# A change to a kernel

A Trainium2 kernel in raw Bass. Each change is traced through the code before it is run; then its result is given, and at the end why.

## The inputs

From the reference program:

~~~python
kernel_name = 'mk_cond_seq_d2_seqx_r4_060ba0'
~~~

The reference program's inputs, by name, type and shape:

~~~text
x: float32 [4, 512, 256]
cond_2048: float32 [4, 512]
mask_BxS_ff1: float32 [4, 512]
mask_BxS_ik0: int32 [4, 512]
L0_cond_norm_w: float32 [256]
L0_cond_norm_b: float32 [256]
L0_cond_q_w: float32 [256, 256]
L0_cond_q_b: float32 [256]
L0_cond_k_w: float32 [256, 256]
L0_cond_k_b: float32 [256]
L0_cond_v_w: float32 [256, 256]
L0_cond_v_b: float32 [256]
L0_cond_emb_w: float32 [512, 512]
L0_cond_emb_b: float32 [512]
L0_cond_sb_norm_w: float32 [256]
L0_cond_sb_norm_b: float32 [256]
L0_cond_out_w: float32 [256, 256]
L0_cond_out_b: float32 [256]
L1_cond_norm_scale: float32 [256]
L1_cond_norm_bias: float32 [256]
L1_cond_Wq: float32 [256, 256]
L1_cond_bq: float32 [256]
L1_cond_Wk: float32 [256, 256]
L1_cond_bk: float32 [256]
L1_cond_Wv: float32 [256, 256]
L1_cond_bv: float32 [256]
L1_cond_film_emb_W: float32 [512, 512]
L1_cond_film_emb_b: float32 [512]
L1_cond_film_norm_scale: float32 [256]
L1_cond_film_norm_bias: float32 [256]
L1_cond_film_out_W: float32 [256, 256]
L1_cond_film_out_b: float32 [256]
~~~

## The kernel

This version passes the check below. Parts that the changes do not touch are left out, as marked.

~~~python
import concourse.bass as bass
from concourse import mybir
from contextlib import ExitStack
F32 = mybir.dt.float32
F32R = mybir.dt.float32r
BF16 = mybir.dt.bfloat16
I32 = mybir.dt.int32
ALU = mybir.AluOpType
ACT = mybir.ActivationFunctionType
AX = mybir.AxisListType
P = 128
LN_EPS = 1e-5
MASK_PENALTY = 1e6
HIDDEN_KEY = -1e30
RSQRT_GUESS = 1597463007.0
NEWTON_STEPS = 3
ROW_MASK = 64
ROW_MAX = 96
ROWS_SCORE = 96
ROWS_SHIFTED = 98
PLACES = {
    0: [[], [("v", 0)], [("ln_next", 0)], [("v", 1), ("ye", 3)]],
# ... lines 23 to 38 left out
NEXT = ("zt", "qk", "ln_next", "z_next")
OWN = ("v", "c", "ye", "yt")
PREPARE = ("w_late", "film_rows", "film_turn", "bias_rows", "bias_turn")
NO_PRODUCT = ("w_late", "ye", "hi_a", "hi_c", "k1e", "k1n", "ln_a", "ln_b", "ln_c", "ln_next", "z_a", "z_b", "z_c", "z_next", "softmax_q")
WITH_PRODUCT = [piece for k in range(16) for place in PLACES[k] for piece in place if piece[0] not in NO_PRODUCT]
BANK = {piece: i % 2 for i, piece in enumerate(WITH_PRODUCT)}
def film_seq_kernel(nc, x, cond_2048, mask_BxS_ff1, mask_BxS_ik0,
# ... lines 46 to 49 left out
    B, T, D = x.shape
    E = cond_2048.shape[1]
    H, DH = 16, 16
    TT = T // P
    KC = D // P
    EC = E // P
    HG = 4
    G = H // HG
    PV_PLACE = 2
    M_HEAD = 32
    LEAD = 6
    assert T == 512 and D == H * DH == 256 and B == 4 and 2 * D == E
    ctx = ExitStack()
    with ctx:
        def sb(name, shape, dt=F32, scope=ctx):
            return scope.enter_context(nc.sbuf_tensor(name, shape, dt))
        def sem(name):
            return ctx.enter_context(nc.semaphore(name))
# ... lines 68 to 84 left out
        x_in = sb("x_in", [P, TT, D])
# ... lines 86 to 99 left out
        yt_sb = sb("yt_sb", [P, T])
# ... lines 101 to 108 left out
        ln = {n: dict(stats=sb(f"stats_{n}", [P, TT, 6]), sum=sb(f"sum_{n}", [P, TT, 2]),
                      diff=sb(f"diff_{n}", [P, TT]), mean=sb(f"mean_{n}", [P, TT]),
                      var=sb(f"var_{n}", [P, TT]), nhalf=sb(f"nhalf_{n}", [P, TT]), y=sb(f"rstd_{n}", [P, TT]),
                      t=sb(f"newton_{n}", [P, TT])) for n in ("next", "last")}
        s_ps, m_ps, y_ps, w_ps = [
            [ctx.enter_context(nc.psum_tensor(f"{name}_ps{i}", [P, T], F32)) for i in range(count)]
            for name, count in (("s", 2), ("m", 3), ("y", 1), ("w", 2))]
        M_COUNT = H * TT
        M_BANK = [i % 3 for i in range(M_COUNT - 1)] + [1]
        M_AGO = [next(a for a in range(1, M_COUNT) if M_BANK[i - a] == M_BANK[i]) for i in range(M_COUNT)]
        VW = DH + 1
# ... lines 120 to 127 left out
        PER = {}
        def batch_sem(name, per):
            s = sem(name)
            PER[name] = per
            return s
        def at(name, b, n):
            return PER[name] * b + n
        S = {name: batch_sem(name, per) for name, per in dict(
# ... lines 136 to 179 left out
        yk = sb("yk", [P, TT, D])
        zn = sb("zn", [P, TT, D])
        x_res = sb("x_res", [P, TT, D])
        film_u = sb("film_u", [P, T])
        at_hi = sb("at_hi", [P, KC, T], F32R)
        at_lo = sb("at_lo", [P, KC, T], F32R)
        q1 = sb("q1_sb", [P, TT, D])
        v1 = sb("v1_sb", [P, TT, D])
        k1 = sb("k1_sb", [P, KC, T])
        film_h = k1
# ... lines 190 to 192 left out
        EB = 16
        CD = 24
        MC = 40
        fcols = cols[:, FW0:FW0 + 8].rearrange("p (l w c) -> p l w c", l=2, w=2)
        def scale_col(w, c):
            n = NW0 if w in (Q0, K0, V0) else NW1
            return cols[:, n + c:n + c + 1]
        def raw(w, c):
            return wperm[:, w, c, :] if w in (Q0, K0) else wraw[:, w, c, :] if w == V0 else wraw_late[:, w - K1, c, :]
        def tiles(ap):
            return ap.rearrange("(t p) d -> p t d", p=P)
        def regroup(ap):
            return ap.rearrange("p (g h d) -> p g d h", g=G, h=HG)
        FILM_STEPS = 11
        block = ctx.enter_context(nc.Block())
        def batch_of(name, n, b, first, last):
            if name in PREPARE:
                return b if first else None
            if name in NEXT or (name == "c" and n == 0):
                return None if last else b + 1
            if name in OWN and not (name in ("ye", "yt") and n == G - 1):
                return b
            return None if first else b - 1
        def pieces(k, place, b, first, last):
            for name, n in PLACES[k][place]:
                bb = batch_of(name, n, b, first, last)
                if bb is not None:
                    yield name, n, bb
        LAST_ONLY = [(name, n) for k in range(H) for place in PLACES[k] for name, n in place
                     if name not in NEXT + OWN + PREPARE or (name in ("ye", "yt") and n == G - 1)]
        def batches(eng, step, prepared, tail):
            for k in range(H):
                step(0, k, True, False)
            prepared()
            with eng.Fori(1, B - 1) as b:
                for k in range(H):
                    step(b, k, False, False)
            for k in range(H):
                step(B - 1, k, False, True)
            tail(B - 1)
        @block.sync
        def _(sp):
            def words(ap):
                return ap.bitcast(F32)
            for i, v in enumerate((norm_w0, norm_b0, norm_w1, norm_b1)):
                sp.dma_start(nrows[KC * i:KC * i + KC, :], v.rearrange("(c p) -> c p", p=P)).then_inc(norm_in, 16)
            row = 0
            for v, n in ((film_w0, KC), (film_b0, KC), (film_w1, KC), (film_b1, KC), (emb_b0, EC), (emb_b1, EC)):
                sp.dma_start(vrows[row:row + n, :], v.rearrange("(c p) -> c p", p=P)).then_inc(vec_in, 16)
                row += n
            sp.dma_start(vrows[CD - 8:CD - 8 + B * EC, :], cond_2048.rearrange("b (k p) -> (b k) p", p=P)).then_inc(vec_in, 16)
            sp.dma_start(vrows[MC - 8:MC - 8 + B * TT, :], mask_BxS_ff1.rearrange("b (t p) -> (b t) p", p=P)).then_inc(vec_in, 16)
            sp.dma_start(hrows_i[:, :], mask_BxS_ik0.rearrange("b (t p) -> (b t) p", p=P)).then_inc(vec_in, 16)
            sp.dma_start(wraw[:, V0, :, :], v_w0.rearrange("(c p) n -> p c n", p=P)).then_inc(wv_in, 16)
            for i, w in enumerate((k_w1, q_w1, v_w1, out_w0, out_w1)):
                sp.dma_start(wraw_late[:, i, :, :], w.rearrange("(c p) n -> p c n", p=P)).then_inc(w_late_in, 16)
            for i, w in enumerate((emb_w0, emb_w1)):
                sp.dma_start(embw[:, i, :, :], w.rearrange("(c p) n -> p c n", p=P)).then_inc(emb_in, 16)
            for i, v in enumerate((out_b0, out_b1)):
                sp.dma_start(outb[:, i, :], v.rearrange("(a n) -> a n", a=1).broadcast_to([P, D])).then_inc(outb_in, 16)
            def fill_group(b, g):
                mc, part = g // 2, slice(64 * (g % 2), 64 * (g % 2) + 64)
                for stack, i, order in ((qs[g], 0, (qk_hi, qk_hi, qk_lo, qk_lo)),
                                        (ks[g], 1, (qk_hi, qk_lo, qk_hi, qk_lo))):
                    for r, src in enumerate(order):
                        sp.dma_start(words(stack[DH * r:DH * r + DH, :, :]), words(src[part, i, mc, :]))\
                          .then_inc(fill[g], 16)
                for r, src in enumerate((mrow_hi, mrow_lo)):
                    sp.dma_start(words(ks[g][ROW_MASK + r:ROW_MASK + r + 1, :, :]),
                                 words(src[:, :]).unsqueeze(1).broadcast_to([1, HG, T])).then_inc(fill[g], 16)
            def shift_rows(b, g):
                sp.wait_ge(S["c_lo"], at("c_lo", b, g + 1))
                for r, src in enumerate((crow_hi, crow_lo)):
                    dst = qs[g][ROW_MAX + r:ROW_MAX + r + 1, :, :]
                    sp.dma_start(words(dst).rearrange("a h (t p) -> a (h t) p", p=P), words(src[:, :]))\
                      .then_inc(c_in[g % 2], 16)
            def step(b, k, first, last):
                if k in (0, 5, 9, 13) and not (last and k > 0):
                    h = k + LEAD
                    sp.wait_ge(S["m_red"], at("m_red", b, TT * h + 1))
                    if first and k == 0:
                        sp.wait_ge(stack_set, 12)
                    fill_group(*{0: (b, 3), 5: (b + 1, 0), 9: (b + 1, 1), 13: (b + 1, 2)}[k])
                if k in (2, 6, 10):
                    shift_rows(b, (k + 2) // 4)
                if not last and k == 14:
                    shift_rows(b + 1, 0)
            sp.wait_ge(S["mrow_lo"], 1)
            for g in range(3):
                sp.wait_ge(stack_set, 3 * g + 3)
                sp.wait_ge(S["qk_lo"], 2 * (g // 2) + 2)
                fill_group(0, g)
            shift_rows(0, 0)
            def tail(b):
                sp.wait_ge(S["stored"], at("stored", b + 1, 16))
            batches(sp, step, lambda: None, tail)
        def newton(pool, which, name, b):
            t = ln[which]
            s, done = S[name], 0
            def after(ins):
                nonlocal done
                done += 1
                ins.then_inc(s, 1)
                pool.wait_ge(s, at(name, b, done))
            for _ in range(NEWTON_STEPS):
                after(pool.tensor_tensor(t["t"][:, :], t["y"][:, :], t["y"][:, :], ALU.mult))
                after(pool.tensor_tensor(t["t"][:, :], t["t"][:, :], t["nhalf"][:, :], ALU.mult))
                after(pool.tensor_tensor(t["t"][:, :], t["t"][:, :], three_halves[:, :], ALU.add))
                after(pool.tensor_tensor(t["y"][:, :], t["y"][:, :], t["t"][:, :], ALU.mult))
        NEWTON = 4 * NEWTON_STEPS
        STATS = TT + 8
        LN_OF = {"next": ("next", x_in, x_in), "a": ("last", y0, zn), "b": ("last", x_res, zn),
                 "c": ("last", yk, zn)}
        @block.gpsimd
        def _(pool):
# ... lines 308 to 310 left out
                               base=0, pattern=[[-1, P]], channel_multiplier=1).then_inc(ident_set, 1)
            for i, v in enumerate((q_b0, k_b0, v_b0)):
                pool.dma_start(brow[:, i, :], v.rearrange("(a n) -> a n", a=1)).then_inc(bias_in, 16)
            def piece(name, n, b):
                if name.startswith("ln_"):
                    which = name[3:]
                    pool.wait_ge(S[f"bn_{which}"], at(f"bn_{which}", b, STATS))
                    newton(pool, LN_OF[which][0], f"newton_{which}", b)
                    if which == "a":
                        pool.wait_ge(S["res_in"], at("res_in", b, 16))
                        if isinstance(b, int) and b == 0:
                            pool.wait_ge(outb_in, 32)
                        pool.tensor_tensor(x_res[:, :, :], x_res[:, :, :],
                                           outb[:, 0:1, :].broadcast_to([P, TT, D]), ALU.add)\
                            .then_inc(S["res_b"], 1)
                if name == "z_b":
                    pool.wait_ge(S["z_b"], at("z_b", b, 4))
                    pool.tensor_tensor(x_res[:, :, :], x_res[:, :, :],
                                       outb[:, 1:2, :].broadcast_to([P, TT, D]), ALU.add)\
                        .then_inc(S["res_c"], 1)
                if name in ("hi_a", "hi_c"):
                    f = "f" + name[-1]
                    pool.wait_ge(S[f + "_hi"], at(f + "_hi", b, n + 1))
                    pool.tensor_tensor(at_lo[:, n, :], film_h[:, n, :], at_hi[:, n, :].bitcast(F32),
                                       ALU.subtract).then_inc(S[f + "_lo"], 1)
            def step(b, k, first, last):
                for place in range(4):
                    for name, n, bb in pieces(k, place, b, first, last):
                        piece(name, n, bb)
            def tail(b):
                for name, n in LAST_ONLY:
                    piece(name, n, b)
            def stack_rows(g):
                for i, (rows, value) in enumerate(((qs[g][ROW_MASK:ROW_MAX, :, :], 1.0),
                                                   (ks[g][ROW_MASK:ROW_MAX, :, :], 0.0),
                                                   (ks[g][ROW_MAX:ROWS_SHIFTED, :, :], 1.0))):
                    pool.memset(rows.bitcast(F32), value).then_inc(stack_set, 1)
                    pool.wait_ge(stack_set, 3 * g + i + 1)
# ... lines 349 to 371 left out
        def _(act):
            act.dma_start(x_in[:, :, :], tiles(x[0])).then_inc(S["x_in"], 16)
            for i, w in enumerate((q_w0, k_w0)):
                act.dma_start(wraw[:, i, :, :], w.rearrange("(c p) n -> p c n", p=P)).then_inc(wqk_in, 16)
            act.dma_start(mrow[:, :], mask_BxS_ff1[0:1, :]).then_inc(S["mrow_in"], 16)
            def weight_hi(w):
                for c in range(KC):
                    if w in (O0, O1):
                        act.activation(wh[:, w, c, :], raw(w, c), ACT.Copy).then_inc(w_hi_set, 1)
                    else:
                        act.activation(wh[:, w, c, :], raw(w, c), ACT.Copy, scale=scale_col(w, c)).then_inc(w_hi_set, 1)
            act.wait_ge(cols_set, 1)
            for w in (Q0, K0):
                act.wait_ge(perm_set, w + 1)
                weight_hi(w)
            def piece(name, n, b):
                if name not in NO_PRODUCT:
                    w_now = w_ps[BANK[name, n]]
                if name == "zt":
                    if n == 0 and not (isinstance(b, int) and b == 0):
                        act.wait_ge(S["v_mm"], at("v_mm", b - 1, 2))
# ... lines 393 to 412 left out
                elif name in ("film_a", "film_c"):
                    f, layer = "f" + name[-1], 0 if name == "film_a" else 1
                    act.wait_ge(S[f + "_mm"], at(f + "_mm", b, n + 1))
                    if n == 0 and layer == 0:
                        act.wait_ge(S["film_now"], at("film_now", b, 2))
                    if n == 1:
                        act.wait_ge(S[f + "_h"], at(f + "_h", b, 1))
                    for which, func, dst in (("_u", ACT.Identity, film_u[:, :]), ("_t", ACT.Tanh, film_h[:, n, :])):
                        act.activation(dst, w_now[:, :], func, scale=film_now[:, layer, 0, n:n + 1],
                                       bias=film_now[:, layer, 1, n:n + 1]).then_inc(S[f + which], 1)
                elif name in ("hi_a", "hi_c"):
                    f = "f" + name[-1]
                    act.wait_ge(S[f + "_h"], at(f + "_h", b, n + 1))
                    act.activation(at_hi[:, n, :], film_h[:, n, :], ACT.Copy).then_inc(S[f + "_hi"], 1)
                elif name == "z1t":
                    act.wait_ge(S["z1_mm"], at("z1_mm", b, n + 1))
                    act.activation(at_hi[:, n, :], w_now[:, :], ACT.Copy).then_inc(S["z1_hi"], 1)
                elif name == "w_late":
                    act.wait_ge(w_late_in, 80)
# ... lines 432 to 457 left out
            def load_batch(b):
                if not isinstance(b, int) or b > 0:
                    act.wait_ge(S["zt_mm"], at("zt_mm", b - 1, 2))
                act.dma_start(x_in[:, :, :], tiles(x[b])).then_inc(S["x_in"], 16)
            def load_mask(b):
                if not isinstance(b, int) or b > 0:
                    act.wait_ge(fill[G - 1], 160 * b)
                act.dma_start(mrow[:, :], mask_BxS_ff1[bass.ds(b, 1), :]).then_inc(S["mrow_in"], 16)
            def load_last(b):
                act.wait_ge(S["stored"], at("stored", b, 16))
                act.dma_start(x_res[:, :, :], tiles(x[b])).then_inc(S["res_in"], 16)
                act.dma_start(hide[:, :].bitcast(I32), mask_BxS_ik0[bass.ds(b, 1), :].broadcast_to([P, T])).then_inc(S["hide_in"], 16)
            def store(b):
                act.wait_ge(S["oc_set"], at("oc_set", b, 2))
                act.dma_start(tiles(out[b]), x_res[:, :, :]).then_inc(S["stored"], 16)
            def exponentials(b, k, j):
                act.wait_ge(S["s_mm"], at("s_mm", b, HG * k + j + 1))
                if not (isinstance(b, int) and H * b + k < 2):
                    act.wait_ge(S["pv"], at("pv", b, HG * (k - 2) + j + 1))
                act.activation(probs[:, k % 2, j, :], s_ps[j % 2][:, :], ACT.Exp).then_inc(S["exp"], 1)
            def step(b, k, first, last):
                if k == 0:
                    if not last:
                        load_batch(b + 1)
                if k == 1 and not first:
                    load_last(b - 1)
                if k == 2 and not last:
                    load_mask(b + 1)
                for place in range(4):
                    exponentials(b, k, place)
                    for name, n, bb in pieces(k, place, b, first, last):
                        piece(name, n, bb)
                if k == H - 1 and not first:
                    store(b - 1)
            def tail(b):
                load_last(b)
                for name, n in LAST_ONLY:
                    piece(name, n, b)
                store(b)
            piece("zt", 0, 0)
            piece("zt", 1, 0)
# ... lines 499 to 503 left out
            act.wait_ge(cols_set, 2)
            act.activation(cond_t[:, :], cols[:, CD:CD + B * EC], ACT.Tanh, scale=0.5).then_inc(cond_set, 1)
            def prepared():
                act.wait_ge(w_lo_set, 16)
                act.wait_ge(film_set, FILM_STEPS)
                act.wait_ge(bias_set, 10)
                act.sem_inc(S["stored"], 16)
            batches(act, step, prepared, tail)
        @block.vector
        def _(dve):
            nm = nc.vector
            def statistics(which, b, wait):
                scratch, src, _ = LN_OF[which]
                t = ln[scratch]
                s, name, done = S[f"bn_{which}"], f"bn_{which}", 0
                def then(ins):
                    nonlocal done
                    done += 1
                    ins.then_inc(s, 1)
                def settled():
                    dve.wait_ge(s, at(name, b, done))
                wait()
                for i in range(TT):
                    then(dve.bn_stats(t["stats"][:, i, :], src[:, i, :]))
                settled()
                even, odd = t["stats"][:, :, 1:3], t["stats"][:, :, 4:6]
                then(dve.tensor_tensor(t["sum"][:, :, :], even, odd, ALU.add))
                then(dve.tensor_tensor(t["diff"][:, :], even[:, :, 0], odd[:, :, 0], ALU.subtract))
                settled()
                then(dve.tensor_scalar(t["mean"][:, :], t["sum"][:, :, 0], 0.5, None, ALU.mult))
                then(dve.tensor_scalar(t["var"][:, :], t["sum"][:, :, 1], 1.0 / D, LN_EPS, ALU.mult, ALU.add))
                then(dve.scalar_tensor_tensor(t["diff"][:, :], t["diff"][:, :], 0.25, t["diff"][:, :],
                                              ALU.mult, ALU.mult))
                settled()
                then(dve.tensor_tensor(t["var"][:, :], t["var"][:, :], t["diff"][:, :], ALU.add))
                settled()
                then(dve.tensor_scalar(t["nhalf"][:, :], t["var"][:, :], -0.5, None, ALU.mult))
                then(dve.tensor_scalar(t["y"][:, :].bitcast(I32), t["var"][:, :].bitcast(I32), -0.5,
                                       RSQRT_GUESS, ALU.mult, ALU.add))
            def normalise(which, b):
                scratch, src, dst = LN_OF[which]
                t = ln[scratch]
                dve.wait_ge(S[f"newton_{which}"], at(f"newton_{which}", b, NEWTON))
                for i in range(TT):
                    dve.tensor_scalar(dst[:, i, :], src[:, i, :], t["mean"][:, i:i + 1], t["y"][:, i:i + 1],
                                      ALU.subtract, ALU.mult).then_inc(S[f"z_{which}"], 1)
            dve.memset(three_halves[:, :], 1.5).then_inc(ones_set, 1)
            dve.memset(ones_row[:, :].bitcast(F32), 1.0).then_inc(ones_set, 1)
            statistics("next", 0, lambda: dve.wait_ge(S["x_in"], 16))
            dve.wait_ge(cols_mm, 1)
            dve.tensor_copy(cols[:, 0:8], y_ps[0][:, 0:8]).then_inc(cols_set, 1)
            dve.wait_ge(wqk_in, 32)
# ... lines 556 to 564 left out
            def weight_lo(w):
                dve.wait_ge(w_hi_set, 2 * w + 2)
                for c in range(KC):
                    if w in (O0, O1):
                        dve.tensor_tensor(wl[:, w, c, :], raw(w, c), wh[:, w, c, :].bitcast(F32), ALU.subtract)\
                           .then_inc(w_lo_set, 1)
                    else:
                        dve.scalar_tensor_tensor(wl[:, w, c, :], raw(w, c), scale_col(w, c),
                                                 wh[:, w, c, :].bitcast(F32), ALU.mult, ALU.subtract)\
                           .then_inc(w_lo_set, 1)
            def split_bias(dst, rows, ps, done):
                dve.tensor_tensor(rows, ps, rows, ALU.add).then_inc(bias_set, 1)
                dve.wait_ge(bias_set, done + 1)
                dve.tensor_copy(bias_hi[:, dst], rows).then_inc(bias_set, 1)
                dve.wait_ge(bias_set, done + 2)
                dve.tensor_tensor(bias_lo[:, dst], rows, bias_hi[:, dst].bitcast(F32), ALU.subtract)\
                   .then_inc(bias_set, 1)
            weight_lo(Q0)
            weight_lo(K0)
            def piece(name, n, b):
                if name not in NO_PRODUCT:
                    w_now = w_ps[BANK[name, n]]
                if name.startswith("ln_"):
                    which = name[3:]
                    ready = {"next": lambda: dve.wait_ge(S["x_in"], at("x_in", b, 16)),
                             "a": lambda: dve.wait_ge(S["y_set"], at("y_set", b, G)),
                             "b": lambda: dve.wait_ge(S["oa_set"], at("oa_set", b, 2)),
                             "c": lambda: dve.wait_ge(S["y1_set"], at("y1_set", b, 4))}[which]
                    statistics(which, b, ready)
                elif name in ("z_a", "z_b", "z_c", "z_next"):
                    normalise(name[2:], b)
                    if name == "z_a":
                        dve.tensor_copy(film_now[:, :, 0, :].unsqueeze(3), film_s[:, :, :, bass.ds(b, 1)]).then_inc(S["film_now"], 1)
# ... lines 598 to 614 left out
                elif name == "c":
# ... lines 616 to 621 left out
                    dve.tensor_tensor(crow_lo[:, :], w_now[0:HG * TT, 0:P], crow_hi[:, :].bitcast(F32),
                                      ALU.subtract).then_inc(S["c_lo"], 1)
                elif name == "yt":
                    dve.wait_ge(S["yt_mm"], at("yt_mm", b, n + 1))
# ... lines 626 to 630 left out
                    dve.tensor_tensor(dst, heads[:, :, :, 0:DH],
                                      recip[:, :].rearrange("p (t h) -> p t h", h=HG).unsqueeze(3)
                                      .broadcast_to([P, TT, HG, DH]), ALU.mult).then_inc(S["y_set"], 1)
                elif name in ("film_a", "film_c"):
                    f = "f" + name[-1]
                    dve.wait_ge(S[f + "_t"], at(f + "_t", b, n + 1))
                    dve.scalar_tensor_tensor(film_h[:, n, :], film_h[:, n, :], 1.0, film_u[:, :],
                                             ALU.add, ALU.mult).then_inc(S[f + "_h"], 1)
                elif name == "out_a":
                    dve.wait_ge(S["oa_mm"], at("oa_mm", b, n + 1))
                    dve.wait_ge(S["res_b"], at("res_b", b, 1))
                    xr = x_res[:, 2 * n:2 * n + 2, :].rearrange("p t d -> p (t d)")
                    dve.tensor_tensor(xr, w_now[:, :], xr, ALU.add).then_inc(S["oa_set"], 1)
                elif name == "z1t":
                    dve.wait_ge(S["z1_hi"], at("z1_hi", b, n + 1))
                    dve.tensor_tensor(at_lo[:, n, :], w_now[:, :], at_hi[:, n, :].bitcast(F32), ALU.subtract)\
                       .then_inc(S["z1_lo"], 1)
                elif name == "k1":
                    dve.wait_ge(S["k1_mm"], at("k1_mm", b, n + 1))
                    dve.wait_ge(S["hide_set"], at("hide_set", b, 1))
                    dve.scalar_tensor_tensor(k1[:, n, :], w_now[:, :], bias_cols[:, 4 + n:5 + n], hide[:, :],
                                             ALU.add, ALU.add).then_inc(S["k1_b"], 1)
                    dve.wait_ge(S["k1_b"], at("k1_b", b, n + 1))
                    dve.tensor_reduce(k1max[:, n:n + 1], k1[:, n, :], AX.X, ALU.max, negate=True)\
# ... lines 655 to 730 left out
            def mask_row(b):
                dve.wait_ge(S["mrow_in"], at("mrow_in", b, 16))
                dve.tensor_scalar(mrow[:, :], mrow[:, :], -1.0, MASK_PENALTY, ALU.add, ALU.mult)\
                   .then_inc(S["mrow_shift"], 1)
                dve.wait_ge(S["mrow_shift"], at("mrow_shift", b, 1))
                dve.tensor_copy(mrow_hi[:, :], mrow[:, :]).then_inc(S["mrow_hi"], 1)
                dve.wait_ge(S["mrow_hi"], at("mrow_hi", b, 1))
                dve.tensor_tensor(mrow_lo[:, :], mrow[:, :], mrow_hi[:, :].bitcast(F32), ALU.subtract)\
                   .then_inc(S["mrow_lo"], 1)
            def mask_cols(b):
                dve.wait_ge(cols_set, 3)
                if not (isinstance(b, int) and b == 0):
                    dve.wait_ge(S["v_set"], at("v_set", b - 1, 4))
                dve.tensor_copy(mcol_now[:, :], cols[:, bass.ds(b * TT + MC, TT)]).then_inc(S["mcol"], 1)
            def maximum(b, h, t):
                g, j = h // HG, h % HG
                if j == 0 and t == 0 and not (isinstance(b, int) and G * b + g < 2):
                    dve.wait_ge(S["c_mm"], at("c_mm", b, g - 1))
                dve.wait_ge(S["m_mm"], at("m_mm", b, TT * h + t + 1))
                dve.tensor_reduce(negmax[:, g % 2, TT * j + t:TT * j + t + 1], m_ps[M_BANK[TT * h + t]][:, :], AX.X,
                                  ALU.max, negate=True).then_inc(S["m_red"], 1)
            def step(b, k, first, last):
                for place in range(TT):
                    if not (last and k + LEAD >= H):
                        maximum(b + (k + LEAD) // H, (k + LEAD) % H, place)
                    before = (k, place - 1) if place > 0 else (k - 1, TT - 1)
                    if before[0] >= 0:
                        for name, n, bb in pieces(*before, b, first, last):
                            piece(name, n, bb)
            def full_step(b, k, first, last):
                if k == 0:
                    mask_cols(b)
                step(b, k, first, last)
                if k == 3 and not last:
                    mask_row(b + 1)
            def tail(b):
                for name, n in LAST_ONLY:
                    piece(name, n, b)
            dve.wait_ge(bias_mm, 1)
            dve.wait_ge(perm_set, 4)
            bp = bperm[:, :, :].rearrange("a w d -> a (w d)")
            dve.tensor_tensor(bp, m_ps[0][0:1, :], bp, ALU.add).then_inc(bias_set, 1)
            piece("zt", 0, 0)
            piece("zt", 1, 0)
            dve.wait_ge(bias_mm, 2)
            dve.tensor_copy(bias_cols[:, 0:4], m_ps[1][:, 0:4]).then_inc(bias_set, 1)
            mask_row(0)
            for n in range(4):
                piece("qk", n, 0)
            dve.wait_ge(vec_in, 16 * 9)
            dve.tensor_scalar(hrows[:, :], hrows_i[:, :], 1.0, None, ALU.is_equal).then_inc(hid_rows, 1)
            dve.wait_ge(bias_mm, 3)
            split_bias(slice(0, D), brow[:, 2, :], s_ps[0][0:1, 0:D], 2)
# ... lines 784 to 788 left out
            dve.wait_ge(cond_set, 1)
            dve.tensor_scalar(cond_h[:, :], cols[:, CD:CD + B * EC], 0.5, None, ALU.mult).then_inc(cond_set, 1)
            dve.wait_ge(cond_set, 2)
            dve.scalar_tensor_tensor(cond_s[:, :], cond_t[:, :], 1.0, cond_h[:, :], ALU.add, ALU.mult)\
# ... lines 793 to 798 left out
            def prepared():
                dve.wait_ge(bias_mm, 6)
                dve.wait_ge(film_mm, 3)
            batches(dve, full_step, prepared, tail)
        @block.tensor
        def _(pe):
            free = [None, None]
            def split_product(dst, lhs, rhs, extra=None, stop_all=True):
                terms = [(a, c, b2) for c in range(KC) for a, b2 in ((0, 0), (0, 1), (1, 0))]
                for i, (a, c, b2) in enumerate(terms):
                    ins = pe.matmul(dst, lhs[a](c), rhs[b2](c), start=(i == 0),
                                    stop=(i == len(terms) - 1 and extra is None))
                if extra is not None:
                    for i, row in enumerate((bias_hi, bias_lo)):
                        ins = pe.matmul(dst, ones_row[:, :], row[:, extra], start=False, stop=(i == 1))
                return ins
            def shift_product(dst, nb, w_of):
                for c in range(KC):
                    ins = pe.matmul(dst, cols[:, nb + c:nb + c + 1], w_of(c), start=(c == 0), stop=(c == KC - 1))
                ins.then_inc(bias_mm, 1)
            def weights(w, cols_of=slice(0, D)):
                return [lambda c: wh[:, w, c, cols_of], lambda c: wl[:, w, c, cols_of]]
            def tokens(hi, lo, t=None):
                s = slice(0, T) if t is None else slice(P * t, P * t + P)
                return [lambda c: hi[:, c, s], lambda c: lo[:, c, s]]
            def turn(dst, src, c, blocks_of):
                for t in range(TT):
                    ins = pe.transpose(dst[:, P * t:P * t + P], blocks_of(src, t, c), ident[:, :])
                return ins
            token_block = lambda src, t, c: src[:, t, P * c:P * c + P]
            feature_block = lambda src, t, c: src[:, c, P * t:P * t + P]
            def piece(name, n, b):
                if name in NO_PRODUCT:
                    return
                bank = BANK[name, n]
                w_now = w_ps[bank]
                if free[bank] is not None:
                    pe.wait_ge(*free[bank])
                def give(reader, b, n):
                    free[bank] = (S[reader], at(reader, b, n))
                if name == "zt":
                    if n == 0:
                        pe.wait_ge(S["z_next"], at("z_next", b, 4))
                    turn(w_now, x_in, n, token_block).then_inc(S["zt_mm"], 1)
                    give("zt_lo", b, n + 1)
                elif name == "qk":
# ... lines 845 to 851 left out
                elif name == "v":
# ... lines 853 to 855 left out
                    for t in (2 * n, 2 * n + 1):
                        ins = split_product(w_now[:, D * (t % 2):D * (t % 2) + D], tokens(zt_hi, zt_lo, t),
                                            weights(V0), extra=slice(0, D))
                    ins.then_inc(S["v_mm"], 1)
                    give("v_set", b, 2 * n + 2)
                elif name == "c":
                    pe.wait_ge(S["m_red"], at("m_red", b, 16 * n + 16))
                    pe.transpose(w_now[0:HG * TT, 0:P], negmax[:, n % 2, :], ident[:, :]).then_inc(S["c_mm"], 1)
                    give("c_lo", b, n + 1)
                elif name in ("film_a", "film_c"):
                    f = "f" + name[-1]
                    if n == 0:
                        z = "z_" + name[-1]
                        pe.wait_ge(S[z], at(z, b, 4))
                    turn(w_now, zn, n, token_block).then_inc(S[f + "_mm"], 1)
                    give(f + "_t", b, n + 1)
                elif name in ("out_a", "out_c"):
                    f, o, w = "f" + name[-1], "o" + name[-1], O0 if name == "out_a" else O1
                    if n == 0:
                        pe.wait_ge(S[f + "_hi"], at(f + "_hi", b, 2))
                        pe.wait_ge(S[f + "_lo"], at(f + "_lo", b, 2))
                    for t in (2 * n, 2 * n + 1):
                        ins = split_product(w_now[:, D * (t % 2):D * (t % 2) + D], tokens(at_hi, at_lo, t),
                                            weights(w))
                    ins.then_inc(S[o + "_mm"], 1)
                    give(o + "_set", b, n + 1)
                elif name == "z1t":
                    if n == 0:
                        pe.wait_ge(S["z_b"], at("z_b", b, 4))
                    turn(w_now, zn, n, token_block).then_inc(S["z1_mm"], 1)
                    give("z1_lo", b, n + 1)
                elif name == "k1":
                    if n == 0:
                        pe.wait_ge(S["z1_hi"], at("z1_hi", b, 2))
                        pe.wait_ge(S["z1_lo"], at("z1_lo", b, 2))
                    split_product(w_now[:, :], weights(K1, slice(P * n, P * n + P)),
                                  tokens(at_hi, at_lo)).then_inc(S["k1_mm"], 1)
                    give("k1_b", b, n + 1)
                elif name == "qv":
# ... lines 895 to 898 left out
                elif name == "k1t":
                    pe.wait_ge(S["k1_n"], at("k1_n", b, n + 1))
                    turn(w_now, k1, n, feature_block).then_inc(S["kt_mm"], 1)
                    give("kt_set", b, n + 1)
                elif name == "q1t":
                    pe.wait_ge(S["q1_exp"], at("q1_exp", b, 1))
                    turn(w_now, q1, n, token_block).then_inc(S["qt_mm"], 1)
                    give("qt_set", b, n + 1)
                elif name == "attn":
# ... lines 908 to 958 left out
            def maxima_scores(b, h, t):
                g, j = h // HG, h % HG
                if t == 0 and j == 0:
                    pe.wait_ge(fill[h // HG], 160 * (b + 1))
                i = TT * h + t
                if not (isinstance(b, int) and M_COUNT * b + i < M_AGO[i]):
                    pe.wait_ge(S["m_red"], at("m_red", b, i - M_AGO[i] + 1))
                pe.matmul(m_ps[M_BANK[TT * h + t]][:, :], qs[g][0:ROWS_SCORE, j, P * t:P * t + P],
                          ks[g][0:ROWS_SCORE, j, :], start=True, stop=True).then_inc(S["m_mm"], 1)
            def scores(b, k, j):
                g, c = k // TT, k % TT
                if c == 0 and j == 0:
                    pe.wait_ge(c_in[g % 2], 32 * (2 * b + g // 2 + 1))
                if not (isinstance(b, int) and 64 * b + HG * k + j < 2):
                    pe.wait_ge(S["exp"], at("exp", b, HG * k + j - 1))
                pe.matmul(s_ps[j % 2][:, :], ks[g][0:ROWS_SHIFTED, j, P * c:P * c + P],
                          qs[g][0:ROWS_SHIFTED, j, :], start=True, stop=True).then_inc(S["s_mm"], 1)
            def products(b, k):
                g, c = k // TT, k % TT
                if c == 0 and not (isinstance(b, int) and G * b + g < 1):
                    pe.wait_ge(S["y_ev"], at("y_ev", b, g))
                if g == 0:
                    pe.wait_ge(S["v_set"], at("v_set", b, c + 1))
                for j in range(HG):
                    pe.wait_ge(S["exp"], at("exp", b, HG * k + j + 1))
                    v = VW * (HG * g + j)
                    pe.matmul(y_ps[0][M_HEAD * j:M_HEAD * j + M_HEAD, :], v_aug[:, c, v:v + M_HEAD],
                              probs[:, k % 2, j, :], start=(c == 0), stop=(c == TT - 1)).then_inc(S["pv"], 1)
            def step(b, k, first, last):
                for place in range(TT):
                    if not (last and k + LEAD >= H):
                        maxima_scores(b + (k + LEAD) // H, (k + LEAD) % H, place)
                    scores(b, k, place)
                    for name, n, bb in pieces(k, place, b, first, last):
                        piece(name, n, bb)
                    if place == PV_PLACE and (k > 0 or not first):
                        products(*((b, k - 1) if k > 0 else (b - 1, H - 1)))
            def full_step(b, k, first, last):
                if k == 0:
                    free[0] = free[1] = (S["m_red"], at("m_red", b, TT * LEAD + 1))
                step(b, k, first, last)
            def tail(b):
                products(b, H - 1)
                for name, n in LAST_ONLY:
                    piece(name, n, b)
            pe.wait_ge(ident_set, 2)
            pe.wait_ge(norm_in, 16 * 4)
            pe.transpose(y_ps[0][:, 0:8], nrows[:, :], ident[0:8, 0:8]).then_inc(cols_mm, 1)
# ... lines 1007 to 1012 left out
            for i in range(2):
                for c in range(KC):
                    ins = pe.transpose(m_ps[1][:, 2 * i + c:2 * i + c + 1], bperm[0:1, i, P * c:P * c + P],
                                       ident[0:1, 0:1])
            ins.then_inc(bias_mm, 1)
            pe.wait_ge(w_lo_set, 4)
            for n in range(4):
# ... lines 1020 to 1033 left out
            def prepared():
                pe.wait_ge(w_lo_set, 16)
                pe.wait_ge(film_set, FILM_STEPS)
                pe.wait_ge(bias_set, 10)
            batches(pe, full_step, prepared, tail)
_NAMES = ['x', 'cond_2048', 'mask_BxS_ff1', 'mask_BxS_ik0'] + [
# ... lines 1040 to 1043 left out
def kernel(**inputs):
# ... lines 1045 to 1050 left out
    for name in _NAMES:
        a = _np.ascontiguousarray(inputs[name])
        arrays[f"in_{name}"] = a
        args.append(nc.dram_tensor(f"in_{name}", a.shape, _mybir.dt.from_np(a.dtype), kind="ExternalInput").ap())
    result = nc.dram_tensor("out_0", inputs['x'].shape, _mybir.dt.float32, kind="ExternalOutput").ap()
# ... lines 1056 to 1059 left out
~~~

## The check

Each version is built for the chip and then run in the instruction-level simulator with its race detector on. The run must end, and the outputs must be finite and agree with the reference within bounds. A version can fail by a data race, a semaphore race, a deadlock, NaN or inf, wrong values, a read of memory that it has not written, or a refusal by the build. The simulator fills memory that was never written with NaN and refuses most reads of bytes that still belong to an earlier tile.

## Change 1, to the kernel above

~~~diff
--- before.py
+++ after.py
@@ -113,6 +113,8 @@
         s_ps, m_ps, y_ps, w_ps = [
             [ctx.enter_context(nc.psum_tensor(f"{name}_ps{i}", [P, T], F32)) for i in range(count)]
             for name, count in (("s", 2), ("m", 3), ("y", 1), ("w", 2))]
+        TAIL_BANKS = [(w_ps[0], None), (w_ps[1], None)] + [(bank, "m_red") for bank in m_ps] + [
+            (bank, "exp") for bank in s_ps]
         M_COUNT = H * TT
         M_BANK = [i % 3 for i in range(M_COUNT - 1)] + [1]
         M_AGO = [next(a for a in range(1, M_COUNT) if M_BANK[i - a] == M_BANK[i]) for i in range(M_COUNT)]
@@ -180,7 +182,7 @@
         yk = sb("yk", [P, TT, D])
         zn = sb("zn", [P, TT, D])
         x_res = sb("x_res", [P, TT, D])
-        film_u = sb("film_u", [P, T])
+        film_u = (sb("film_u", [P, T]), yt_sb)
         at_hi = sb("at_hi", [P, KC, T], F32R)
         at_lo = sb("at_lo", [P, KC, T], F32R)
         q1 = sb("q1_sb", [P, TT, D])
@@ -220,6 +222,14 @@
                     yield name, n, bb
         LAST_ONLY = [(name, n) for k in range(H) for place in PLACES[k] for name, n in place
                      if name not in NEXT + OWN + PREPARE or (name in ("ye", "yt") and n == G - 1)]
+        TAIL_TURN = {}
+        for piece_of_tail in LAST_ONLY:
+            if piece_of_tail[0] not in NO_PRODUCT:
+                TAIL_TURN[piece_of_tail] = (len(TAIL_TURN) + 1) % len(TAIL_BANKS)
+        def bank_of(name, n, in_tail):
+            if name in NO_PRODUCT:
+                return None
+            return TAIL_BANKS[TAIL_TURN[name, n]][0] if in_tail else w_ps[BANK[name, n]]
         def batches(eng, step, prepared, tail):
             for k in range(H):
                 step(0, k, True, False)
@@ -286,6 +296,19 @@
             def tail(b):
                 sp.wait_ge(S["stored"], at("stored", b + 1, 16))
             batches(sp, step, lambda: None, tail)
+        def newton_fused(dve, which, name, b):
+            t = ln[which]
+            s, done = S[name], 0
+            def after(ins, count=1):
+                nonlocal done
+                done += count
+                ins.then_inc(s, count)
+                dve.wait_ge(s, at(name, b, done))
+            for _ in range(NEWTON_STEPS):
+                after(dve.tensor_tensor(t["t"][:, :], t["y"][:, :], t["y"][:, :], ALU.mult))
+                after(dve.tensor_tensor(t["t"][:, :], t["t"][:, :], t["nhalf"][:, :], ALU.mult))
+                after(dve.scalar_tensor_tensor(t["y"][:, :], t["t"][:, :], 1.5, t["y"][:, :],
+                                               ALU.add, ALU.mult), 2)
         def newton(pool, which, name, b):
             t = ln[which]
             s, done = S[name], 0
@@ -311,11 +334,12 @@
                                base=0, pattern=[[-1, P]], channel_multiplier=1).then_inc(ident_set, 1)
             for i, v in enumerate((q_b0, k_b0, v_b0)):
                 pool.dma_start(brow[:, i, :], v.rearrange("(a n) -> a n", a=1)).then_inc(bias_in, 16)
-            def piece(name, n, b):
+            def piece(name, n, b, in_tail=False):
                 if name.startswith("ln_"):
                     which = name[3:]
                     pool.wait_ge(S[f"bn_{which}"], at(f"bn_{which}", b, STATS))
-                    newton(pool, LN_OF[which][0], f"newton_{which}", b)
+                    if not in_tail:
+                        newton(pool, LN_OF[which][0], f"newton_{which}", b)
                     if which == "a":
                         pool.wait_ge(S["res_in"], at("res_in", b, 16))
                         if isinstance(b, int) and b == 0:
@@ -328,7 +352,7 @@
                     pool.tensor_tensor(x_res[:, :, :], x_res[:, :, :],
                                        outb[:, 1:2, :].broadcast_to([P, TT, D]), ALU.add)\
                         .then_inc(S["res_c"], 1)
-                if name in ("hi_a", "hi_c"):
+                if name in ("hi_a", "hi_c") and not in_tail:
                     f = "f" + name[-1]
                     pool.wait_ge(S[f + "_hi"], at(f + "_hi", b, n + 1))
                     pool.tensor_tensor(at_lo[:, n, :], film_h[:, n, :], at_hi[:, n, :].bitcast(F32),
@@ -339,7 +363,7 @@
                         piece(name, n, bb)
             def tail(b):
                 for name, n in LAST_ONLY:
-                    piece(name, n, b)
+                    piece(name, n, b, True)
             def stack_rows(g):
                 for i, (rows, value) in enumerate(((qs[g][ROW_MASK:ROW_MAX, :, :], 1.0),
                                                    (ks[g][ROW_MASK:ROW_MAX, :, :], 0.0),
@@ -384,9 +408,8 @@
             for w in (Q0, K0):
                 act.wait_ge(perm_set, w + 1)
                 weight_hi(w)
-            def piece(name, n, b):
-                if name not in NO_PRODUCT:
-                    w_now = w_ps[BANK[name, n]]
+            def piece(name, n, b, in_tail=False):
+                w_now = bank_of(name, n, in_tail)
                 if name == "zt":
                     if n == 0 and not (isinstance(b, int) and b == 0):
                         act.wait_ge(S["v_mm"], at("v_mm", b - 1, 2))
@@ -415,9 +438,7 @@
                     act.wait_ge(S[f + "_mm"], at(f + "_mm", b, n + 1))
                     if n == 0 and layer == 0:
                         act.wait_ge(S["film_now"], at("film_now", b, 2))
-                    if n == 1:
-                        act.wait_ge(S[f + "_h"], at(f + "_h", b, 1))
-                    for which, func, dst in (("_u", ACT.Identity, film_u[:, :]), ("_t", ACT.Tanh, film_h[:, n, :])):
+                    for which, func, dst in (("_u", ACT.Identity, film_u[n][:, :]), ("_t", ACT.Tanh, film_h[:, n, :])):
                         act.activation(dst, w_now[:, :], func, scale=film_now[:, layer, 0, n:n + 1],
                                        bias=film_now[:, layer, 1, n:n + 1]).then_inc(S[f + which], 1)
                 elif name in ("hi_a", "hi_c"):
@@ -490,9 +511,10 @@
                 if k == H - 1 and not first:
                     store(b - 1)
             def tail(b):
-                load_last(b)
                 for name, n in LAST_ONLY:
-                    piece(name, n, b)
+                    piece(name, n, b, True)
+                    if name == "ye":
+                        load_last(b)
                 store(b)
             piece("zt", 0, 0)
             piece("zt", 1, 0)
@@ -522,8 +544,8 @@
                     ins.then_inc(s, 1)
                 def settled():
                     dve.wait_ge(s, at(name, b, done))
-                wait()
                 for i in range(TT):
+                    wait(i)
                     then(dve.bn_stats(t["stats"][:, i, :], src[:, i, :]))
                 settled()
                 even, odd = t["stats"][:, :, 1:3], t["stats"][:, :, 4:6]
@@ -549,7 +571,7 @@
                                       ALU.subtract, ALU.mult).then_inc(S[f"z_{which}"], 1)
             dve.memset(three_halves[:, :], 1.5).then_inc(ones_set, 1)
             dve.memset(ones_row[:, :].bitcast(F32), 1.0).then_inc(ones_set, 1)
-            statistics("next", 0, lambda: dve.wait_ge(S["x_in"], 16))
+            statistics("next", 0, lambda i: dve.wait_ge(S["x_in"], 16))
             dve.wait_ge(cols_mm, 1)
             dve.tensor_copy(cols[:, 0:8], y_ps[0][:, 0:8]).then_inc(cols_set, 1)
             dve.wait_ge(wqk_in, 32)
@@ -581,16 +603,17 @@
                    .then_inc(bias_set, 1)
             weight_lo(Q0)
             weight_lo(K0)
-            def piece(name, n, b):
-                if name not in NO_PRODUCT:
-                    w_now = w_ps[BANK[name, n]]
+            def piece(name, n, b, in_tail=False):
+                w_now = bank_of(name, n, in_tail)
                 if name.startswith("ln_"):
                     which = name[3:]
-                    ready = {"next": lambda: dve.wait_ge(S["x_in"], at("x_in", b, 16)),
-                             "a": lambda: dve.wait_ge(S["y_set"], at("y_set", b, G)),
-                             "b": lambda: dve.wait_ge(S["oa_set"], at("oa_set", b, 2)),
-                             "c": lambda: dve.wait_ge(S["y1_set"], at("y1_set", b, 4))}[which]
+                    ready = {"next": lambda i: dve.wait_ge(S["x_in"], at("x_in", b, 16)),
+                             "a": lambda i: dve.wait_ge(S["y_set"], at("y_set", b, G)),
+                             "b": lambda i: dve.wait_ge(S["oa_set"], at("oa_set", b, i // 2 + 1)),
+                             "c": lambda i: dve.wait_ge(S["y1_set"], at("y1_set", b, i + 1))}[which]
                     statistics(which, b, ready)
+                    if in_tail:
+                        newton_fused(dve, LN_OF[which][0], f"newton_{which}", b)
                 elif name in ("z_a", "z_b", "z_c", "z_next"):
                     normalise(name[2:], b)
                     if name == "z_a":
@@ -634,8 +657,13 @@
                 elif name in ("film_a", "film_c"):
                     f = "f" + name[-1]
                     dve.wait_ge(S[f + "_t"], at(f + "_t", b, n + 1))
-                    dve.scalar_tensor_tensor(film_h[:, n, :], film_h[:, n, :], 1.0, film_u[:, :],
+                    dve.scalar_tensor_tensor(film_h[:, n, :], film_h[:, n, :], 1.0, film_u[n][:, :],
                                              ALU.add, ALU.mult).then_inc(S[f + "_h"], 1)
+                elif name in ("hi_a", "hi_c") and in_tail:
+                    f = "f" + name[-1]
+                    dve.wait_ge(S[f + "_hi"], at(f + "_hi", b, n + 1))
+                    dve.tensor_tensor(at_lo[:, n, :], film_h[:, n, :], at_hi[:, n, :].bitcast(F32),
+                                      ALU.subtract).then_inc(S[f + "_lo"], 1)
                 elif name == "out_a":
                     dve.wait_ge(S["oa_mm"], at("oa_mm", b, n + 1))
                     dve.wait_ge(S["res_b"], at("res_b", b, 1))
@@ -765,7 +793,7 @@
                     mask_row(b + 1)
             def tail(b):
                 for name, n in LAST_ONLY:
-                    piece(name, n, b)
+                    piece(name, n, b, True)
             dve.wait_ge(bias_mm, 1)
             dve.wait_ge(perm_set, 4)
             bp = bperm[:, :, :].rearrange("a w d -> a (w d)")
@@ -802,7 +830,7 @@
             batches(dve, full_step, prepared, tail)
         @block.tensor
         def _(pe):
-            free = [None, None]
+            free = [None] * len(TAIL_BANKS)
             def split_product(dst, lhs, rhs, extra=None, stop_all=True):
                 terms = [(a, c, b2) for c in range(KC) for a, b2 in ((0, 0), (0, 1), (1, 0))]
                 for i, (a, c, b2) in enumerate(terms):
@@ -821,17 +849,19 @@
             def tokens(hi, lo, t=None):
                 s = slice(0, T) if t is None else slice(P * t, P * t + P)
                 return [lambda c: hi[:, c, s], lambda c: lo[:, c, s]]
-            def turn(dst, src, c, blocks_of):
+            def turn(dst, src, c, blocks_of, arrived=None):
                 for t in range(TT):
+                    if arrived is not None:
+                        pe.wait_ge(*arrived(t))
                     ins = pe.transpose(dst[:, P * t:P * t + P], blocks_of(src, t, c), ident[:, :])
                 return ins
             token_block = lambda src, t, c: src[:, t, P * c:P * c + P]
             feature_block = lambda src, t, c: src[:, c, P * t:P * t + P]
-            def piece(name, n, b):
+            def piece(name, n, b, in_tail=False):
                 if name in NO_PRODUCT:
                     return
-                bank = BANK[name, n]
-                w_now = w_ps[bank]
+                bank = TAIL_TURN[name, n] if in_tail else BANK[name, n]
+                w_now = bank_of(name, n, in_tail)
                 if free[bank] is not None:
                     pe.wait_ge(*free[bank])
                 def give(reader, b, n):
@@ -864,10 +894,9 @@
                     give("c_lo", b, n + 1)
                 elif name in ("film_a", "film_c"):
                     f = "f" + name[-1]
-                    if n == 0:
-                        z = "z_" + name[-1]
-                        pe.wait_ge(S[z], at(z, b, 4))
-                    turn(w_now, zn, n, token_block).then_inc(S[f + "_mm"], 1)
+                    z = "z_" + name[-1]
+                    turn(w_now, zn, n, token_block, (lambda t: (S[z], at(z, b, t + 1))) if n == 0 else None)\
+                        .then_inc(S[f + "_mm"], 1)
                     give(f + "_t", b, n + 1)
                 elif name in ("out_a", "out_c"):
                     f, o, w = "f" + name[-1], "o" + name[-1], O0 if name == "out_a" else O1
@@ -880,9 +909,8 @@
                     ins.then_inc(S[o + "_mm"], 1)
                     give(o + "_set", b, n + 1)
                 elif name == "z1t":
-                    if n == 0:
-                        pe.wait_ge(S["z_b"], at("z_b", b, 4))
-                    turn(w_now, zn, n, token_block).then_inc(S["z1_mm"], 1)
+                    turn(w_now, zn, n, token_block, (lambda t: (S["z_b"], at("z_b", b, t + 1))) if n == 0 else None)\
+                        .then_inc(S["z1_mm"], 1)
                     give("z1_lo", b, n + 1)
                 elif name == "k1":
                     if n == 0:
@@ -999,8 +1027,11 @@
                 step(b, k, first, last)
             def tail(b):
                 products(b, H - 1)
+                for i, (_, reader) in enumerate(TAIL_BANKS):
+                    if reader is not None:
+                        free[i] = (S[reader], at(reader, b, H * TT))
                 for name, n in LAST_ONLY:
-                    piece(name, n, b)
+                    piece(name, n, b, True)
             pe.wait_ge(ident_set, 2)
             pe.wait_ge(norm_in, 16 * 4)
             pe.transpose(y_ps[0][:, 0:8], nrows[:, :], ident[0:8, 0:8]).then_inc(cols_mm, 1)
~~~

### Trace

1. The diff, hunk by hunk.
 - `TAIL_BANKS`: seven PSUM tiles: two `w_ps`, three `m_ps`, two `s_ps`.
 - `film_u` becomes a pair `(film_u, yt_sb)`.
 - `TAIL_TURN` and `bank_of`: tail pieces take banks in rotation, the first one index 1.
 - `newton_fused`: three DVE ops per Newton step, the last one incrementing by 2.
 - Pool: in the tail, skips `newton` and the `hi_a`/`hi_c` subtraction.
 - ACT: uses `bank_of`, drops the `f_h` wait at n = 1, writes `film_u[n]`, and calls `load_last` after `ye` in the tail.
 - DVE: `wait(i)` per row in `statistics`, `newton_fused` after it in the tail, `film_u[n]`, and the tail `hi` subtraction into `at_lo`.
 - PE: seven `free` entries, per-block waits in `turn`, finer waits in `film_*` and `z1t`, and `free` for the m and s banks at the tail.

2. PSUM space and ownership. The banks are 2 + 3 + 1 + 2 = 8 of [128, 512] fp32, 2 KiB each, and no new PSUM is allocated. `TAIL_TURN` is keyed by `LAST_ONLY`, the list every engine's tail walks, so writer and readers of one piece name the same bank. The first product piece takes index 1, the sixth takes 6, the seventh takes 0.

3. Can PE overwrite an m or s bank still being read? The tail sets `free[i] = (S[reader], at(reader, b, H * TT))`. For m this asks for 64 `m_red` of batch 3, and `maximum` runs for h = 0..15, t = 0..3, which is 64. For s, `exponentials` gives 4 increments at each of 16 steps, also 64. Both counts cover the last reader. `free[0]` and `free[1]` keep the reader of the last step. After the rotation, `give` replaces each entry. These banks are guarded.

4. Does `film_u[1] = yt_sb` clash? Its shape is `[P, T]` fp32, which fits. In the tail, `film_a` reaches ACT only through `fa_mm`, which follows `z_a`, then `newton_a`, then `y_set` of all groups, which follows `yt_mm`. The `yt` reads are therefore over. In the loop, the order of `film_c`, `ye` and `yt` lies in `PLACES`, whose lines are mostly left out, as are the `ye` bodies. The printed part that helps is that ACT's `hi_*` at n = 1 waits for `f_h` 2, so an ACT write issued after it follows the DVE read. The rest stays open and is not counted as a fault.

5. Dropped wait: `if n == 1: act.wait_ge(S[f + "_h"], at(f + "_h", b, 1))`. It protected the single `film_u` between n = 0 and n = 1. With two buffers, n = 1 writes other bytes, and `film_h[:, 1, :]` is disjoint from `film_h[:, 0, :]`. Reuse of `film_u[0]` by the next film stage follows `hi_*`, which waits `f_h`. This closes.

6. Finer readiness counts. `oa_set` gains one per half of `x_res`: rows 0 and 1 need 1, rows 2 and 3 need 2, and `i // 2 + 1` gives 1, 1, 2, 2. `z_*` increments once per row, and `turn` asks t + 1 for block t. For n = 1 no wait is given, but n = 0 on the same PE queue already waited for 4. The `y1_set` lines are left out, although its total of 4 matches `i + 1`.

7. Tail `hi` subtraction on DVE. It waits `f_hi` n + 1, and reads `film_h` and `at_hi`, both SBUF. `film_h` came from DVE's own op, but ACT's `hi` waited `f_h` for that op before raising `f_hi`, so DVE's wait carries the order. Earlier Pool increments of `fa_lo` (2 per batch) are followed by PE's wait and by `oa_mm`, which DVE waits for in `out_a`. No two unordered engines raise the semaphore.

8. The `load_last` move. It is called after the piece named `ye` in the tail. `LAST_ONLY` keeps `ye` only for n = 3, so it runs once. It still waits `stored`, and Pool's `res_in` and the DVE stages come later in the list. ACT does not need the load before that point.

9. Semaphore arithmetic of `newton_fused`. Per step the increments are 1, 1, 2, and three steps give 12 = `NEWTON`, so `normalise` is released by the right count. The formula `(t + 1.5) * y`, with `t = y*y*nhalf`, is the same Newton step. The increment of 2 on a DVE op stands against the Trainium skill's overview, which says compute semaphores increment by 1. Whether the builder enforces this is not shown, so it is only a possible refusal.

10. Are the operands of the first `newton_fused` op ready? Pool used to run `pool.wait_ge(S[f"bn_{which}"], at(f"bn_{which}", b, STATS))` before Newton. Pool still runs that wait, but the arithmetic has moved to DVE.
 - Counting `done` inside `statistics`: bn_stats gives 4, sum and diff 6, mean, var and diff 9, var 10, nhalf 11, y 12 = `STATS`.
 - The last `settled()` stands after count 10.
 - The last two instructions are `then(dve.tensor_scalar(t["nhalf"]...))` and `then(dve.tensor_scalar(t["y"][:, :].bitcast(I32), ...))`, and nothing follows them.

11. The next DVE instruction in the tail is `dve.tensor_tensor(t["t"][:, :], t["y"][:, :], t["y"][:, :], ALU.mult)`. It reads `t["y"]`, written by the instruction directly before it. No `wait_ge` lies between them: `newton_fused` starts with the op, and its waits in `after` come only after each op. The hunks inside `statistics` change only `wait()` to `wait(i)`, so no `settled()` was added at its end.

12. Does the engine's own order cover this? The Trainium skill's VectorE page states that the DRAIN does not make a same-engine read after write safe without a semaphore, one intervening DVE op or strict ordering. Here no op intervenes for `y`. The kernel's own style agrees: `settled()` after each dependent group, `split_bias` waiting between its ops, and `k1` waiting `k1_b` before its reduce. For `nhalf`, the second Newton op reads it after a wait on `newton_*`, and one op lies between.

13. Can another wait supply the order by chance? The new `wait(i)` precedes the stats, and `after` waits on `newton_*` only after each op. Pool's wait on `bn_*` does not hold DVE back. So the read of `rstd_last` is unordered on every schedule in the tail, first at `ln_a` of batch 3, again at `ln_b` and `ln_c`.

14. Weighing. The missing wait between the write of `y` and its read is certain and follows from printed lines. The in-loop reuse of `yt_sb` and the increment of 2 are only possible faults. The tail is traced only after the loops, but the race is met whenever it runs. The forecast is a data race on the `y` tile of the `last` scratch.

Verdict before the run: it fails with a data race (chance of passing: 12 in 100).

### Result

The version failed with a data race.

~~~text
RaceCondition: Single-core race (core 0)
READ(rstd_last) without proper synchronization with prior op WRITE(rstd_last) which is DVE instruction #740, but this READ is only synchronized with DVE instructions through #738.
Prior Instruction I-3072 : DVE TensorScalarPtr out=[dt.int32@rstd_last_set:[[4, 128], [1, 4]]] in=[dt.int32@var_last_set:[[4, 128], [1, 4]], -0.5, 1597463007] op0=AluOpType.mult reverse0=False op1=AluOpType.add reverse1=False apply_transpose=False is_tensor_scalar_addr=False is_scalar_tensor_tensor=False is_tensor_tensor_scan=False negate_second_output=False  update:S[bn_a]++1
Current Instruction I-3073 : DVE TensorTensor out=[dt.float32@newton_last_set:[[4, 128], [1, 4]]] in=[dt.float32@rstd_last_set:[[4, 128], [1, 4]], dt.float32@rstd_last_set:[[4, 128], [1, 4]]] op=AluOpType.mult  update:S[newton_a]++1
~~~

## Trying a fix

Steps 10 to 13 found it: I-3072 is the guess for `rstd_last`, DVE #740, and I-3073 opens `newton_fused`. #738, the `var` add, is covered by the last `settled()`. A wait for `STATS` must stand before Newton; it also covers `nhalf`, #739.

~~~diff
--- before.py
+++ after.py
@@ -614,4 +614,5 @@
                     statistics(which, b, ready)
                     if in_tail:
+                        dve.wait_ge(S[f"bn_{which}"], at(f"bn_{which}", b, STATS))
                         newton_fused(dve, LN_OF[which][0], f"newton_{which}", b)
                 elif name in ("z_a", "z_b", "z_c", "z_next"):
~~~

`STATS` is 12, which the twelve `then` calls reach, so the wait can end and orders both `nhalf` and `y` before Newton in all three tail stages. No count changes. The message also shows that the build accepted the increment of 2. What remains is a hidden fault later in the tail, in the bank rotation, the split waits or the left-out bodies; their printed parts trace clean, so a pass is likelier. Chance of passing: 84 in 100.

The patched version passed the check.

The pass confirms that the wait for `STATS` closes the race on `rstd_last` and that no second fault lay behind it in the simulator; the patched version was not run on a chip. The patch cures the fault and keeps the whole change. It gives up only DVE's freedom to start Newton before its own statistics have completed, and the one line serves `ln_a`, `ln_b` and `ln_c`.

## Why change 1 failed

The deciding rule is that program order on VectorE does not make a read after a write safe. The Trainium skill's VectorE page states it and reports stale reads on trn2 with no semaphore between consecutive DVE ops, so a chip is likely harmed; this kernel was not run on one. Before the change Pool did the Newton reads, behind its own wait for all of `STATS`.

The trace in hindsight. Steps 10 to 13 decided it and hold. Step 2 says that every engine's tail walks `LAST_ONLY`; SP's tail only waits for `stored`, and SP touches no PSUM bank, so the step's conclusion stands. Step 12 miscounts on a side point: two DVE ops, the write of `y` and the first Newton op, lie between the write of `nhalf` and its read, not one. Step 4 rested on left-out lines of `PLACES` and the `ye` bodies, and step 6 on the left-out `y1_set` lines; the pass of the patched version settles both for the simulator. Step 9's doubt is settled too: the increment of 2 in `newton_fused` builds and passes there. The `yt_sb` reuse and that increment are both in the patched version.

To carry over. When a computation moves onto the engine that produces its inputs, check that the wait its old engine made, or another that covers the same writes, stands before the first dependent read, since on VectorE program order alone does not order a read after a write.
